# Reworked prologue of the GAT kernel: layer-norm statistics spread over smaller groups and finer steps, attention logits carried pre-multiplied by −SLOPE, the X scale folded into the column exponential, and bias and adjacency work moved earlier

A Trainium2 kernel in raw Bass, reviewed for correctness before it was run.

## The reference

~~~python
import numpy as np
import jax
import jax.numpy as jnp
def _softmax(x, axis=-1):
    return jax.nn.softmax(x, axis=axis)
def _gelu(x):
    return jax.nn.gelu(x, approximate=True)
def _silu(x):
    return jax.nn.silu(x)
def _sigmoid(x):
    return jax.nn.sigmoid(x)
def _layernorm(x, axis=-1, eps=1e-5):
    m = jnp.mean(x, axis=axis, keepdims=True)
    v = jnp.var(x, axis=axis, keepdims=True)
    return (x - m) / jnp.sqrt(v + eps)
def _scatter_add(tgt, idx, src, axis=0):
    return tgt.at[idx].add(src)
def _segment_sum(src, seg, n):
    return jax.ops.segment_sum(src, seg, n)
kernel_name = 'mk_adj_preln_d1_adj_256_5315cd'
def setup_inputs(seed: int = 0):
    np.random.seed(seed)
    _w = jnp.asarray
    def _rec_inputs():
        import jax
        import jax.numpy as jnp
        _gk = jax.random.key(seed)
        x = -0.0005207 + 1.001 * jax.random.normal(jax.random.fold_in(_gk, 1), (8192, 256), jnp.float32)
        _a = jax.random.bernoulli(jax.random.fold_in(_gk, 2), 0.00390625, (8192, 8192))
        adj = _a.astype(jnp.int32)
        return x, adj
    x, adj = _rec_inputs()
    def _L0_gnn_setup():
        import jax, jax.numpy as jnp
        import numpy as np
        N, F_IN, F_OUT = (8192, 256, 256)
        ALPHA = 0.2
        NEG = -9000000000000000.0
        key = jax.random.key(seed)
        k1, k2, k3, k4, k5 = jax.random.split(key, 5)
        h = jax.random.normal(k1, (N, F_IN), dtype=jnp.float32)
        adj = jax.random.randint(k2, (N, N), 0, 2, dtype=jnp.int32)
        W_w = jax.random.normal(k3, (F_IN, F_OUT), dtype=jnp.float32) / np.sqrt(F_IN)
        W_b = jax.random.normal(k4, (F_OUT,), dtype=jnp.float32) * 0.01
        a = jax.random.normal(k5, (2 * F_OUT, 1), dtype=jnp.float32) / np.sqrt(2 * F_OUT)
        return {'h': h, 'adj': adj, 'W_w': W_w, 'W_b': W_b, 'a': a}
    _L0_gnn_all = _L0_gnn_setup()
    _L0_gnn_in = {k: v for k, v in _L0_gnn_all.items() if k in ('W_w', 'W_b', 'a', )}
    del _L0_gnn_all
    return {
        "x": x,
        "adj": adj,
        "L0_gnn_W_w": _L0_gnn_in["W_w"],
        "L0_gnn_W_b": _L0_gnn_in["W_b"],
        "L0_gnn_a": _L0_gnn_in["a"],
    }
def reference(x, adj, L0_gnn_W_w, L0_gnn_W_b, L0_gnn_a):
    import jax
    import jax.numpy as jnp
    def _L0_gnn_ref(h, adj, W_w, W_b, a):
        import jax, jax.numpy as jnp
        import numpy as np
        N, F_IN, F_OUT = (8192, 256, 256)
        ALPHA = 0.2
        NEG = -9000000000000000.0
        Wh = h @ W_w + W_b
        a1 = a[:F_OUT, 0]
        a2 = a[F_OUT:, 0]
        e = jax.nn.leaky_relu((Wh @ a1)[:, None] + (Wh @ a2)[None, :], negative_slope=ALPHA)
        attention = jnp.where(adj > 0, e, NEG)
        attention = jax.nn.softmax(attention, axis=1)
        h_prime = attention @ Wh
        return h_prime
    h = jnp.maximum(_layernorm(x, axis=-1), 0.0)
    x = x + _L0_gnn_ref(h, adj, L0_gnn_W_w, L0_gnn_W_b, L0_gnn_a)
    return x
_drawn_inputs = setup_inputs
def setup_inputs(seed=0):
    import zlib
    import numpy as np
    out = dict(_drawn_inputs(seed))
    spreads = {}
    factors = {'L0_gnn_W_b': 6.633}
    for name, (base, spread) in spreads.items():
        noise = np.random.default_rng([zlib.crc32(name.encode()), seed]).standard_normal(out[name].shape)
        drawn = base * np.exp(spread * noise) if base else spread * noise
        out[name] = jnp.asarray(drawn.astype(out[name].dtype))
    for name, factor in factors.items():
        out[name] = (out[name] * factor).astype(out[name].dtype)
    return out
~~~

## The kernel before

This version passed the check below.

~~~python
import concourse.bass as bass
from concourse import mybir
from contextlib import ExitStack
F32 = mybir.dt.float32
F16 = mybir.dt.float16
BF16 = mybir.dt.bfloat16
I32 = mybir.dt.int32
U8 = mybir.dt.uint8
ALU = mybir.AluOpType
ACT = mybir.ActivationFunctionType
AX = mybir.AxisListType
P = 128
QP = 32
NQ = P // QP
SLOPE = 0.2
EPS = 1e-5
EXPONENT = 0x7F800000
HEADROOM = 2.0 ** 11
TOP_WEIGHT = 2.0 ** -2
SCALE = 2.0 ** 14
TINY = 2.0 ** -100
RSQRT_SEED = float(0x5F3759DF)
ROOT_ABOVE = float(0x1FC00000)
def gat_layer(nc, x, adj, W_w, W_b, a, out):
    N, F = x.shape
    F1 = F + 1
    F2 = F + 2
    NB = N // P
    R = 1024
    NS = N // R
    M = R // P
    H = M // 2
    NC = 4
    Y = NB // NC
    CW = Y // 4
    NI = Y // 2
    NK = NB // 2
    SETS = 8
    SQ = R // QP // SETS
    NSET = NC * SETS
    R8 = 12
    RING = 4
    KF = F // P
    PAIRS = NB // 2
    WH = 6
    EARLY = 8
    TURNED = 4
    GROUPS = [(0, 0, 1, 0), (0, 1, 2, 4), (0, 2, 4, 8), (1, 0, 2, Y), (1, 2, 4, Y + 8), (2, 0, 4, 2 * Y), (3, 0, 4, 3 * Y)]
    STATS_AT = [None, None, (0, 2), (2, 2), (5, 2), (8, 4), (14, 4)]
    XG = Y
    x_cols = x.rearrange("(a k w c e) f -> a k c w (e f)", a=NQ, k=NC, w=CW, c=QP)
    x_rows = x.rearrange("(s h m p) f -> s h p m f", h=2, m=H, p=P)
    out_rows = out.rearrange("(s h m p) f -> s h p m f", h=2, m=H, p=P)
    adj_v = adj.rearrange("(s n q r) (a k j) -> s n k a r q j", n=SETS, q=SQ, r=QP, a=NQ, k=NC)
    q_dram = nc.dram_tensor("q_rows", [NS, R], F32)
    q_store = q_dram.ap().rearrange("s r -> (s r)").rearrange("(a z c e) -> a c z e", a=NQ, z=NC * CW, c=QP)
    ctx = ExitStack()
    with ctx:
        def sb(name, shape, dt):
            return ctx.enter_context(nc.sbuf_tensor(name, shape, dt))
        def sem(name):
            return ctx.enter_context(nc.semaphore(name))
        X = sb("X", [P, NB, F2], F32)
        X16 = X[:, :, :].bitcast(F16).rearrange("p b (k f) -> p b k f", k=2)
        rows8 = sb("adj_rows8", [P, R8, SQ, 4 * QP * CW], U8)
        cols8 = sb("adj_cols8", [P, 2, CW, R, 4], U8)
        xr = sb("xr", [P, 2, H, F], F32)
        tiny = sb("tiny", [P, P], BF16)
        mean = sb("mean_wh", [P, F2], F16)
        r_j = sb("r_j", [P, NB], F32)
        r_2 = r_j[:, :].rearrange("p (k e) -> p k e", e=2)
        c_j = sb("c_j", [P, NB], F32)
        sigma = sb("sigma", [P, NB // 2], F32)
        rden = sb("rden", [P, M], F32)
        EB = 2 * RING
        work = sb("work", [P, 2 * RING * R + EB * R + R], F32)
        Wt = work[:, 0:2 * RING * R].rearrange("p (u e i) -> p u e i", u=RING, e=2)
        Et = work[:, 2 * RING * R:(2 * RING + EB) * R].bitcast(F16).rearrange("p (b k i) -> p b k i", b=EB, k=2)
        q_odd = sb("q_odd", [P, R], F32)
        q_bc = [work[:, (2 * RING + EB) * R:], q_odd[:, :]]
        x_in = work[:, 0:NB * F].rearrange("p (b f) -> p b f", b=NB)
        scratch = xr[:, :, :, :].rearrange("p k m f -> p (k m f)")
        hT = scratch[:, 0:512].rearrange("p (k f) -> p k f", k=2)
        ones = scratch[:, 512:640]
        a_row = scratch[:, 640:1152].rearrange("p (n f) -> p n f", n=2)
        hb = scratch[:, 640:896]
        prod = scratch[:, 1152:1408]
        st = scratch[:, 1408:1504].rearrange("p (n v) -> p n v", n=XG)
        mv = scratch[:, 1504:1536].rearrange("p (n v) -> p n v", n=XG)
        var = scratch[:, 1536:1552]
        newt = scratch[:, 1552:1568]
        rstd = scratch[:, 1568:1632]
        shift = scratch[:, 1632:1696]
        mean_hi = scratch[:, 1696:1824].bitcast(F16)
        s_t = scratch[:, 1824:1952].rearrange("p (b n) -> p b n", n=2)
        t_top = scratch[:, 1952:1984]
        t_fac = scratch[:, 1984:2016]
        h_sum = sb("h_sum", [P, F], F32)
        mean_f = sb("mean_f", [P, F], F32)
        Wx = q_odd[:, 0:KF * F2].rearrange("p (k f) -> p k f", k=KF)
        bias = q_odd[:, KF * F2:(KF + 1) * F2]
        ident = q_odd[:, (KF + 1) * F2:(KF + 1) * F2 + P]
        t_j = sb("t_j", [P, NB], F32)
        z_j = sb("z_j", [P, NB], F32)
        q_j = sb("q_j", [P, NB], F32)
        ext = sb("ext", [P, 2], F32)
        top = sb("top", [P, 2], F32)
        sc = sb("sc", [P, 32], F32)
        GROUP = [max(g for g in range(len(GROUPS)) if GROUPS[g][3] <= b) for b in range(NB)]
        acc = ctx.enter_context(nc.psum_tensor("acc", [P, M, 512], F32))
        ps_hT = [acc[:, 0, :], acc[:, 1, :]]
        ps_wh = acc[:, 2:2 + WH, :]
        ps_sum = acc[:, 7, 0:1]
        ps_top = acc[:, 0, :]
        ps_mean = acc[:, 1, :]
        ps_hb = acc[:, 2, :]
        s_par = sem("params_loaded")
        s_bias = sem("bias_loaded")
        s_x = [sem(f"x_loaded{k}") for k in range(len(GROUPS))]
        s_rows = [sem(f"adj_loaded{k}") for k in range(R8)]
        s_q0 = sem("first_q_stored")
        s_qst = sem("q_stored")
        s_q = sem("q_loaded")
        s_xr = [sem(f"x_rows_loaded{k}") for k in range(2)]
        s_xb = [sem(f"x_rows_and_bias{k}") for k in range(2)]
        s_out = [sem(f"out_stored{k}") for k in range(2)]
        s_ident = sem("ident_step")
        s_ones = sem("ones_ready")
        s_wsq = sem("w_squares_in_partition")
        s_wa = sem("w_a_ready")
        s_sq = sem("squares_in_psum")
        s_sqr = sem("squares_read")
        s_bound = sem("bound_ready")
        s_chain = sem("vector_chain")
        s_bn = sem("bn_step")
        s_norm = sem("norm_factors_ready")
        s_h = sem("h_ready")
        s_ht = sem("h_transposed")
        s_hT = [sem("hT_even_ready"), sem("hT_odd_ready")]
        s_hsum = sem("h_summed")
        s_whp = sem("wh_in_psum")
        s_st = sem("s_t_read")
        s_tt = sem("greater_t_ready")
        s_cexp = sem("column_exps_ready")
        s_c = sem("column_factors_ready")
        s_xhi = sem("x_hi_ready")
        s_X = sem("X_ready")
        s_den = sem("denominator_columns_ready")
        s_ext = sem("extremes_ready")
        s_extT = sem("extremes_transposed")
        s_dg = sem("extremes_on_diagonal")
        s_top = sem("extremes_of_all_ready")
        s_zt = sem("exponents_ready")
        s_exp = sem("exps_ready")
        s_qn = sem("q_ready")
        s_rf = sem("r_and_sigma_ready")
        s_col = sem("h_sums_in_psum")
        s_hb = sem("mean_h_ready")
        s_tot = sem("mean_wh_in_psum")
        s_mean = sem("mean_wh_ready")
        s_T = sem("adj_transposed")
        s_W = sem("products_ready")
        s_M = sem("weights_ready")
        s_H = sem("weights_hi_ready")
        s_E = sem("weights_split")
        s_pe = sem("units_multiplied")
        s_fin = sem("acc_complete")
        s_rden = sem("rden_ready")
        s_ev = sem("acc_read")
        NPE = NK - 3
        block = ctx.enter_context(nc.Block())
        @block.sync
        def _(sp):
            def load_x(g):
                k, lo, hi, b = GROUPS[g]
                xk = x_in[:, k * Y:(k + 1) * Y, :].rearrange("p (w e) f -> p w (e f)", e=4)
                for q in range(NQ):
                    sp.dma_start(xk[QP * q:QP * (q + 1), lo:hi], x_cols[q, k][:, lo:hi]).then_inc(s_x[g], 16)
            load_x(0)
            for k in range(KF):
                sp.dma_start(Wx[:, k, 0:F], W_w[k * P:(k + 1) * P, :]).then_inc(s_par, 16)
            for k in range(2):
                sp.dma_start(a_row[:, k, :], a[k * F:(k + 1) * F, :].rearrange("f o -> o f").broadcast_to([P, F])).then_inc(s_par, 16)
            sp.dma_start(bias[:, 0:F], W_b.rearrange("(o f) -> o f", o=1).broadcast_to([P, F])).then_inc(s_bias, 16)
            for g in range(1, len(GROUPS)):
                load_x(g)
            def load_q(s):
                sp.dma_start(q_bc[s % 2], q_dram.ap()[s:s + 1, :].broadcast_to([P, R])).then_inc(s_q, 16)
            def load_xr(s, half):
                sp.dma_start(xr[:, half], x_rows[s, half]).then_inc(s_xr[half], 16)
            def store(s, half):
                sp.dma_start(out_rows[s, half], xr[:, half]).then_inc(s_out[half], 16)
            def store_q(q, lo, hi, done):
                sp.dma_start(q_store[q][:, lo:hi], q_j[QP * q:QP * (q + 1), 4 * lo:4 * hi].rearrange("p (z e) -> p z e", e=4)).then_inc(done, 16)
            NZ = NC * CW
            sp.wait_ge(s_qn, 1)
            store_q(0, 0, NZ // 2, s_q0)
            sp.wait_ge(s_q0, 16)
            load_q(0)
            store_q(0, NZ // 2, NZ, s_qst)
            for q in range(1, NQ):
                store_q(q, 0, NZ, s_qst)
            sp.wait_ge(s_qst, 16 * NQ)
            sp.wait_ge(s_X, NB)
            sp.wait_ge(s_mean, 1)
            for s in range(NS):
                if s + 1 < NS:
                    sp.wait_ge(s_W, NK * s + 1)
                    load_q(s + 1)
                if s:
                    for half in range(2):
                        sp.wait_ge(s_ev, M * s - H * (1 - half))
                        store(s - 1, half)
                for half in range(2):
                    if s:
                        sp.wait_ge(s_out[half], 16 * s)
                    load_xr(s, half)
            for half in range(2):
                sp.wait_ge(s_ev, M * NS - H * (1 - half))
                store(NS - 1, half)
            for half in range(2):
                sp.wait_ge(s_out[half], 16 * NS)
        @block.gpsimd
        def _(pool):
            nc.gpsimd.memset(ident, 0.0).then_inc(s_ident, 1)
            pool.wait_ge(s_ident, 1)
            nc.gpsimd.affine_select(out=ident, in_=ident, compare_op=ALU.not_equal, fill=1.0, base=0,
                                    pattern=[[-1, P]], channel_multiplier=1).then_inc(s_ident, 1)
            def add_h(b):
                pool.wait_ge(s_h, b + 1)
                if b > 1:
                    pool.wait_ge(s_hsum, b - 1)
                first = x_in[:, 0, :] if b == 1 else h_sum[:, :]
                nc.gpsimd.tensor_tensor(h_sum[:, :], first, x_in[:, b, :], ALU.add).then_inc(s_hsum, 1)
            def load_quadrant(n, q):
                s, k, m = n // NSET, n % NSET // SETS, n % SETS
                pool.dma_start(rows8[QP * q:QP * (q + 1), n % R8], adj_v[s, m, k, q]).then_inc(s_rows[n % R8], 16)
            def load_adj(n):
                if n >= R8:
                    pool.wait_ge(s_T, n - R8 + 1)
                for q in range(NQ):
                    load_quadrant(n, q)
            def add_bias(s, half):
                pool.wait_ge(s_xr[half], 16 * s + 16)
                pool.dma_start(xr[:, half], W_b.rearrange("(o m f) -> o m f", o=1, m=1).broadcast_to([P, H, F]),
                               accum_op=ALU.add).then_inc(s_xb[half], 16)
            for b in range(1, NB):
                add_h(b)
                if EARLY <= b < EARLY + NQ * SETS:
                    load_quadrant(*divmod(b - EARLY, NQ))
            pool.wait_ge(s_q, 16)
            for n in range(SETS, NSET * NS):
                load_adj(n)
                if n % NSET == 2 * R8 + 3:
                    for half in range(2):
                        add_bias(n // NSET, half)
        @block.scalar
        def _(act):
            act.wait_ge(s_ones, 1)
            nc.scalar.activation(sc[:, 20:21], ones[:, 0:1], ACT.Exp)
            act.wait_ge(s_par, 16 * (KF + 2))
            nc.scalar.activation(prod, Wx[:, 0, 0:F], ACT.Square, accum_out=sc[:, 0:1])
            nc.scalar.activation(X[:, NB - 3, 0:F], Wx[:, 1, 0:F], ACT.Square, accum_out=sc[:, 1:2]).then_inc(s_wsq, 1)
            def normalise(b):
                act.wait_ge(s_norm, GROUP[b] + 1)
                nc.scalar.activation(x_in[:, b, :], x_in[:, b, :], ACT.Relu, scale=rstd[:, b:b + 1],
                                     bias=shift[:, b:b + 1]).then_inc(s_h, 1)
            def copy_hT(b):
                act.wait_ge(s_ht, b + 1)
                if b >= 2:
                    act.wait_ge(s_whp, b - 1)
                nc.scalar.copy(hT[:, 0, :], ps_hT[0][:, 0:F]).then_inc(s_hT[0], 1)
            def column_exps(p):
                act.wait_ge(s_tt, p + 1)
                nc.scalar.activation(c_j[:, 2 * p:2 * p + 2], s_t[:, 2 * p:2 * p + 2, 1], ACT.Exp, scale=SLOPE,
                                     bias=t_top[:, p:p + 1]).then_inc(s_cexp, 1)
            def x_high(b):
                act.wait_ge(s_c, b // 2 + 1)
                nc.scalar.mul(X16[:, b, 0, 0:F], ps_wh[:, b % WH, 0:F], c_j[:, b:b + 1]).then_inc(s_xhi, 1)
            normalise(0)
            normalise(1)
            copy_hT(0)
            normalise(2)
            for p in range(PAIRS + 1):
                if p >= 2:
                    x_high(2 * p - 4)
                    x_high(2 * p - 3)
                if 2 * p + 3 < NB:
                    normalise(2 * p + 3)
                if p >= 1:
                    column_exps(p - 1)
                if 2 * p + 2 < NB:
                    copy_hT(2 * p + 2)
                if 2 * p + 4 < NB:
                    normalise(2 * p + 4)
            def product(g, i):
                s, k = g // NC, NI * (g % NC) + i
                if k == 0:
                    act.wait_ge(s_q, 16 * s + 16)
                before = NK * s + k - RING
                if before >= 0:
                    act.wait_ge(s_E, before + 1)
                for e in range(2):
                    ins = nc.scalar.mul(Wt[:, i % RING, e, :], q_bc[s % 2], r_j[:, 2 * k + e:2 * k + e + 1])
                ins.then_inc(s_W, 1)
            def high(g, i):
                s, k = g // NC, NI * (g % NC) + i
                act.wait_ge(s_M, NK * s + k + 1)
                before = NK * s + k - RING
                if before >= 0:
                    row, u = before // NK, before % NK
                    if u >= NK - 2:
                        act.wait_ge(s_fin, M * row + M)
                    else:
                        act.wait_ge(s_pe, NPE * row + max(u, 1))
                at = 2 * (i % RING)
                nc.scalar.mul(Et[:, at:at + 2, 0, :], Wt[:, i % RING], SCALE).then_inc(s_H, 1)
            act.wait_ge(s_zt, 1)
            nc.scalar.activation(q_j[:, :], z_j[:, :], ACT.Exp, scale=1.0 - SLOPE)
            nc.scalar.activation(sc[:, 9:10], sc[:, 5:6], ACT.Exp, scale=1.0 - SLOPE).then_inc(s_exp, 1)
            act.wait_ge(s_zt, 2)
            nc.scalar.activation(r_j[:, :], t_j[:, :], ACT.Exp, scale=1.0 - SLOPE)
            nc.scalar.activation(t_fac, t_top, ACT.Exp, scale=-1.0, bias=sc[:, 13:14]).then_inc(s_exp, 1)
            x_high(NB - 2)
            x_high(NB - 1)
            act.wait_ge(s_rf, 1)
            def between_rows(g):
                product(g, 5)
                high(g, 2)
            product(0, 0)
            product(0, 1)
            high(0, 0)
            product(0, 2)
            high(0, 1)
            product(0, 3)
            product(0, 4)
            for g in range(NC * NS):
                for i in range(NI):
                    later, at = divmod(NI * g + i + RING, NI)
                    if g == 0 and i == 0:
                        continue
                    if g and g % NC == 0 and i == 1:
                        between_rows(g)
                    if g and g % NC == 0 and i in (1, 2):
                        if i == 2:
                            high(g, 3)
                            product(g, 6)
                        continue
                    after, turn = divmod(NI * g + i + 1, NI)
                    if after < NC * NS:
                        high(after, turn)
                    if later < NC * NS:
                        product(later, at)
        @block.vector
        def _(dve):
            steps = [0]
            def step(ins):
                steps[0] += 1
                ins.then_inc(s_chain, 1)
                dve.wait_ge(s_chain, steps[0])
            nc.vector.memset(ones, 1.0).then_inc(s_ones, 1)
            nc.vector.memset(tiny[:, :], TINY)
            step(nc.vector.memset(mean[:, :], 0.0))
            def stats(g, lo, hi):
                b = GROUPS[g][3]
                dve.wait_ge(s_x[g], 16 * NQ)
                for n in range(lo, hi):
                    nc.vector.bn_stats(st[:, n, :], x_in[:, b + n, :]).then_inc(s_bn, 1)
            def of_group(g):
                k, lo, hi, b = GROUPS[g]
                return b, 4 * (hi - lo)
            def variance(g):
                b, n = of_group(g)
                dve.wait_ge(s_bn, b + n)
                for i in range(n):
                    ins = nc.vector.bn_aggr(mv[:, i, :], st[:, i, :])
                step(ins)
                step(nc.vector.tensor_scalar(var[:, 0:n], mv[:, 0:n, 1], EPS, None, ALU.add))
            def guess(g):
                b, n = of_group(g)
                step(nc.vector.tensor_scalar(rstd[:, b:b + n].bitcast(I32), var[:, 0:n].bitcast(I32), -0.5, RSQRT_SEED, ALU.mult, ALU.add))
            def root(g):
                b, n = of_group(g)
                a, y = newt[:, 0:n], rstd[:, b:b + n]
                step(nc.vector.scalar_tensor_tensor(out=a, in0=y, scalar=-0.5, in1=y, op0=ALU.mult, op1=ALU.mult))
                step(nc.vector.tensor_tensor(a, a, var[:, 0:n], ALU.mult))
                step(nc.vector.scalar_tensor_tensor(out=y, in0=a, scalar=1.5, in1=y, op0=ALU.add, op1=ALU.mult))
            def shifts(g):
                b, n = of_group(g)
                nc.vector.scalar_tensor_tensor(out=shift[:, b:b + n], in0=mv[:, 0:n, 0], scalar=-1.0, in1=rstd[:, b:b + n],
                                               op0=ALU.mult, op1=ALU.mult).then_inc(s_norm, 1)
                dve.wait_ge(s_norm, g + 1)
            def copy_hT(b):
                dve.wait_ge(s_ht, b + 1)
                if b >= 2:
                    dve.wait_ge(s_whp, b - 1)
                nc.vector.tensor_copy(hT[:, 1, :], ps_hT[1][:, 0:F]).then_inc(s_hT[1], 1)
            def read_s_t(p):
                dve.wait_ge(s_whp, 2 * p + 2)
                at = 2 * p % WH
                nc.vector.tensor_copy(s_t[:, 2 * p:2 * p + 2, :], ps_wh[:, at:at + 2, F:F2]).then_inc(s_st, 1)
            def greater_t(p):
                dve.wait_ge(s_st, p + 1)
                nc.vector.tensor_scalar(t_top[:, p:p + 1], s_t[:, 2 * p, 1:2], s_t[:, 2 * p + 1, 1:2], -SLOPE,
                                        ALU.max, ALU.mult).then_inc(s_tt, 1)
            def scale_columns(p):
                dve.wait_ge(s_cexp, p + 1)
                c = c_j[:, 2 * p:2 * p + 2]
                nc.vector.tensor_scalar(c, c, sc[:, 8:9], 2.0, ALU.mult, ALU.mult).then_inc(s_c, 1)
            def x_low(b):
                dve.wait_ge(s_xhi, b + 1)
                nc.vector.scalar_tensor_tensor(out=X16[:, b, 1, 0:F], in0=ps_wh[:, b % WH, 0:F], scalar=c_j[:, b:b + 1],
                                               in1=X16[:, b, 0, 0:F], op0=ALU.mult, op1=ALU.subtract).then_inc(s_X, 1)
            def inverse_power(o, v, top_value):
                step(nc.vector.tensor_scalar(o.bitcast(I32), v.bitcast(I32), EXPONENT, EXPONENT, ALU.bitwise_and, ALU.bitwise_xor))
                step(nc.vector.tensor_scalar(o, o, top_value, None, ALU.mult))
            def first_groups():
                stats(0, 0, 4)
                variance(0)
                guess(0)
                for n in range(3):
                    root(0)
                shifts(0)
                dve.wait_ge(s_par, 16 * (KF + 2))
                for k in range(KF):
                    for n in range(2):
                        ins = nc.vector.tensor_tensor_reduce(out=X[:, NB - 1 - n, 0:F], in0=Wx[:, k, 0:F], in1=a_row[:, n, :],
                                                             scale=1.0, scalar=0.0, op0=ALU.mult, op1=ALU.add,
                                                             accum_out=Wx[:, k, F + n:F + n + 1])
                        if n:
                            ins.then_inc(s_wa, 1)
                            dve.wait_ge(s_wa, k + 1)
                stats(1, 0, 4)
                variance(1)
                guess(1)
                for n in range(3):
                    root(1)
                shifts(1)
                dve.wait_ge(s_wsq, 1)
                nc.vector.tensor_tensor(sc[:, 16:17], sc[:, 0:1], sc[:, 1:2], ALU.add).then_inc(s_bound, 1)
            def bounds():
                dve.wait_ge(s_sq, 1)
                nc.vector.tensor_copy(sc[:, 2:3], ps_sum).then_inc(s_sqr, 1)
                dve.wait_ge(s_sqr, 1)
                step(nc.vector.tensor_scalar(sc[:, 3:4].bitcast(I32), sc[:, 2:3].bitcast(I32), 0.5, ROOT_ABOVE, ALU.mult, ALU.add))
                step(nc.vector.tensor_scalar(sc[:, 3:4], sc[:, 3:4], float(F) ** 0.5, 1.0, ALU.mult, ALU.max))
                inverse_power(sc[:, 8:9], sc[:, 3:4], HEADROOM)
            def norms(p, place):
                for g in range(2, len(GROUPS)):
                    at, turns = STATS_AT[g]
                    n = p - at
                    if place == 0 and 0 <= n < turns:
                        stats(g, 4 * n, 4 * n + 4)
                    if place == 0 and n == turns:
                        variance(g)
                    if place == 1 and n == turns:
                        guess(g)
                        root(g)
                    if place == 2 and n == turns:
                        root(g)
                    if place == 3 and n == turns:
                        root(g)
                        shifts(g)
            def pair(p):
                copy_hT(2 * p + 1)
                if p >= 1:
                    read_s_t(p - 1)
                norms(p, 0)
                if p >= 1:
                    greater_t(p - 1)
                norms(p, 1)
                if p >= 2:
                    x_low(2 * p - 4)
                norms(p, 2)
                if p >= 2:
                    x_low(2 * p - 3)
                norms(p, 3)
                if p >= 1:
                    scale_columns(p - 1)
            def transpose(g, m):
                n = SETS * g + m
                dve.wait_ge(s_rows[n % R8], 16 * NQ * (n // R8 + 1))
                if g > 1:
                    dve.wait_ge(s_M, NI * (g - 1))
                rows = cols8[:, g % 2, :, m * SQ * QP:(m + 1) * SQ * QP, :].rearrange("p w i e -> p w (i e)").bitcast(I32)
                nc.vector.transpose(rows.rearrange("p w (q r) -> p q w r", q=SQ),
                                    rows8[:, n % R8].bitcast(I32).rearrange("p q (w c) -> p q w c", w=CW)).then_inc(s_T, 1)
            first_groups()
            for p in range(PAIRS):
                pair(p)
                if p == 0:
                    bounds()
                if p >= PAIRS - TURNED:
                    transpose(0, p - PAIRS + TURNED)
            read_s_t(PAIRS - 1)
            dve.wait_ge(s_st, PAIRS)
            t_in = s_t[:, :, 1]
            nc.vector.tensor_reduce(ext[:, 0:1], t_in, AX.X, ALU.max)
            step(nc.vector.tensor_reduce(sc[:, 4:5], t_in, AX.X, ALU.min))
            nc.vector.tensor_scalar(ext[:, 1:2], sc[:, 4:5], -1.0, None, ALU.mult).then_inc(s_ext, 1)
            greater_t(PAIRS - 1)
            dve.wait_ge(s_bias, 16)
            for n in range(2):
                ins = nc.vector.tensor_tensor_reduce(out=X[:, NB - 1 - n, 0:F], in0=bias[:, 0:F], in1=a_row[:, n, :],
                                                     scale=1.0, scalar=0.0, op0=ALU.mult, op1=ALU.add,
                                                     accum_out=bias[:, F + n:F + n + 1])
            step(ins)
            step(nc.vector.tensor_tensor(sc[:, 24:25], bias[:, F:F + 1], bias[:, F + 1:F + 2], ALU.add))
            dve.wait_ge(s_extT, 1)
            step(nc.vector.tensor_reduce(sc[0:2, 21:22], ps_top[0:2, 0:P], AX.X, ALU.max))
            nc.vector.tensor_scalar(sc[0:2, 22:24], ident[0:2, 0:2], sc[0:2, 21:22], None, ALU.mult).then_inc(s_dg, 1)
            x_low(NB - 4)
            dve.wait_ge(s_top, 1)
            step(nc.vector.tensor_copy(top[:, :], ps_top[:, P:P + 2]))
            step(nc.vector.tensor_scalar(sc[:, 10:11], top[:, 0:1], -1.0, None, ALU.mult))
            nc.vector.tensor_scalar(sc[:, 5:6], top[:, 0:1], top[:, 1:2], None, ALU.add)
            step(nc.vector.tensor_scalar(z_j[:, :], s_t[:, :, 0], sc[:, 24:25], sc[:, 10:11], ALU.add, ALU.max))
            nc.vector.tensor_scalar(z_j[:, :], z_j[:, :], top[:, 1:2], top[:, 1:2], ALU.min, ALU.subtract).then_inc(s_zt, 1)
            nc.vector.tensor_scalar(sc[:, 13:14], top[:, 0:1], -SLOPE, None, ALU.mult)
            nc.vector.tensor_scalar(t_j[:, :], t_in, top[:, 1:2], None, ALU.add).then_inc(s_zt, 1)
            scale_columns(PAIRS - 1)
            dve.wait_ge(s_exp, 1)
            inverse_power(sc[:, 14:15], sc[:, 9:10], TOP_WEIGHT)
            nc.vector.tensor_scalar(q_j[:, :], q_j[:, :], sc[:, 14:15], None, ALU.mult).then_inc(s_qn, 1)
            dve.wait_ge(s_exp, 2)
            nc.vector.tensor_scalar(sigma[:, :], t_fac, sc[:, 14:15], None, ALU.mult)
            for e in range(2):
                ins = nc.vector.tensor_tensor(r_2[:, :, e], r_2[:, :, e], t_fac, ALU.mult)
            ins.then_inc(s_rf, 1)
            dve.wait_ge(s_rf, 1)
            x_low(NB - 3)
            x_low(NB - 2)
            x_low(NB - 1)
            dve.wait_ge(s_col, 1)
            nc.vector.tensor_scalar(hb, ps_hb[:, 0:F], 1.0 / N, None, ALU.mult).then_inc(s_hb, 1)
            dve.wait_ge(s_c, PAIRS)
            step(nc.vector.tensor_copy(X16[:, :, 0, F], c_j[:, :]))
            nc.vector.tensor_tensor(X16[:, :, 1, F], c_j[:, :], X16[:, :, 0, F], ALU.subtract).then_inc(s_den, 1)
            for m in range(TURNED, SETS):
                transpose(0, m)
            dve.wait_ge(s_tot, 1)
            nc.vector.tensor_copy(mean[0:1, F:F1], sc[0:1, 8:9])
            step(nc.vector.tensor_scalar(mean_f[:, :], ps_mean[:, 0:F], sc[:, 8:9], None, ALU.mult))
            step(nc.vector.tensor_copy(mean_hi, mean_f[:, :]))
            nc.vector.tensor_copy(mean[0:1, 0:F], mean_hi[0:1, :])
            nc.vector.tensor_tensor(mean[QP:QP + 1, 0:F], mean_f[QP:QP + 1, :], mean_hi[QP:QP + 1, :], ALU.subtract).then_inc(s_mean, 1)
            def weights(g, i):
                k = NI * (g % NC) + i
                dve.wait_ge(s_W, NI * g + i + 1)
                dve.wait_ge(s_T, SETS * (g + 1))
                edges = cols8[:, g % 2, i // 2, :, 2 * (i % 2):2 * (i % 2) + 2].rearrange("p i e -> p e i")
                slot = Wt[:, i % RING]
                nc.vector.scalar_tensor_tensor(out=slot, in0=slot, scalar=sigma[:, k:k + 1], in1=edges,
                                               op0=ALU.max, op1=ALU.min).then_inc(s_M, 1)
            def low(g, i):
                dve.wait_ge(s_H, NI * g + i + 1)
                at = 2 * (i % RING)
                nc.vector.scalar_tensor_tensor(out=Et[:, at:at + 2, 1, :], in0=Wt[:, i % RING], scalar=SCALE,
                                               in1=Et[:, at:at + 2, 0, :], op0=ALU.mult, op1=ALU.subtract).then_inc(s_E, 1)
            def finish(s, half):
                lo = H * half
                dve.wait_ge(s_fin, M * s + (lo + H))
                dve.wait_ge(s_xb[half], 16 * s + 16)
                nc.vector.reciprocal(rden[:, lo:lo + H], acc[:, lo:lo + H, F]).then_inc(s_rden, 1)
                dve.wait_ge(s_rden, 2 * s + (half + 1))
                for m in range(lo, lo + H):
                    nc.vector.scalar_tensor_tensor(out=xr[:, half, m - lo, :], in0=acc[:, m, 0:F], scalar=rden[:, m:m + 1],
                                                   in1=xr[:, half, m - lo, :], op0=ALU.mult, op1=ALU.add).then_inc(s_ev, 1)
            def turn(g, m):
                if g + 1 < NC * NS:
                    transpose(g + 1, m)
            def chunk(g):
                for i in range(NI - 1):
                    weights(g, i + 1)
                    low(g, i)
                    turn(g, i)
                turn(g, NI - 1)
                if g + 1 < NC * NS:
                    weights(g + 1, 0)
                low(g, NI - 1)
            def chunk_after_last(g):
                weights(g, 1)
                low(g, 0)
                turn(g, 0)
                weights(g, 2)
                low(g, 1)
                weights(g, 3)
                turn(g, 1)
                finish(g // NC - 1, 0)
                weights(g, 4)
                finish(g // NC - 1, 1)
                weights(g, 5)
                low(g, 2)
                turn(g, 2)
                low(g, 3)
                weights(g, 6)
                turn(g, 3)
                low(g, 4)
                turn(g, 4)
                weights(g, 7)
                low(g, 5)
                turn(g, 5)
                low(g, 6)
                turn(g, 6)
                turn(g, 7)
                weights(g + 1, 0)
                low(g, 7)
            weights(0, 0)
            for g in range(NC * NS):
                if g and g % NC == 0:
                    chunk_after_last(g)
                else:
                    chunk(g)
            for half in range(2):
                finish(NS - 1, half)
        @block.tensor
        def _(pe):
            pe.wait_ge(s_ident, 2)
            def transpose_h(b):
                k = b % 2
                pe.wait_ge(s_h, b + 1)
                if b >= 2:
                    pe.wait_ge(s_hT[k], b // 2)
                for c in range(KF):
                    ins = nc.tensor.transpose(ps_hT[k][:, c * P:(c + 1) * P], x_in[:, b, c * P:(c + 1) * P], ident)
                ins.then_inc(s_ht, 1)
            def project(b):
                k = b % 2
                pe.wait_ge(s_hT[k], b // 2 + 1)
                if b >= WH:
                    pe.wait_ge(s_X, b - WH + 1)
                for c in range(KF):
                    ins = nc.tensor.matmul(ps_wh[:, b % WH, 0:F2], hT[:, k, c * P:(c + 1) * P], Wx[:, c, :],
                                           start=(c == 0), stop=(c == KF - 1))
                ins.then_inc(s_whp, 1)
            transpose_h(0)
            transpose_h(1)
            pe.wait_ge(s_wa, KF)
            project(0)
            transpose_h(2)
            project(1)
            pe.wait_ge(s_ones, 1)
            pe.wait_ge(s_bound, 1)
            nc.tensor.matmul(ps_sum, ones, sc[:, 16:17], start=True, stop=True).then_inc(s_sq, 1)
            for b in range(2, NB - 1):
                transpose_h(b + 1)
                if b == 5:
                    pe.wait_ge(s_sqr, 1)
                project(b)
            project(NB - 1)
            pe.wait_ge(s_ext, 1)
            nc.tensor.matmul(ps_top[0:2, 0:P], ext[:, :], ident, start=True, stop=True).then_inc(s_extT, 1)
            pe.wait_ge(s_dg, 1)
            nc.tensor.matmul(ps_top[:, P:P + 2], ones[0:2, :], sc[0:2, 22:24], start=True, stop=True).then_inc(s_top, 1)
            pe.wait_ge(s_hsum, NB - 1)
            pe.wait_ge(s_X, NB - 3)
            for c in range(KF):
                ins = nc.tensor.matmul(ps_hb[:, c * P:(c + 1) * P], h_sum[:, c * P:(c + 1) * P], ones, start=True, stop=True)
            ins.then_inc(s_col, 1)
            pe.wait_ge(s_hb, 1)
            for c in range(KF):
                ins = nc.tensor.matmul(ps_mean[:, 0:F], hb[:, c * P:(c + 1) * P], Wx[:, c, 0:F], start=(c == 0), stop=(c == 1))
            ins.then_inc(s_tot, 1)
            pe.wait_ge(s_mean, 1)
            pe.wait_ge(s_X, NB)
            pe.wait_ge(s_den, 1)
            def part(m, k, e, n, last=False):
                return nc.tensor.matmul(acc[:, m, 0:F1], Et[:, 2 * (k % RING) + e, 1 if n == 2 else 0, m * P:(m + 1) * P],
                                        X16[:, 2 * k + e, 1 if n == 1 else 0, 0:F1], start=False, stop=last)
            def start(m):
                nc.tensor.matmul(acc[:, m, 0:F1], tiny[:, :], mean[:, 0:F1], start=True, stop=False)
            def first_units(s):
                pe.wait_ge(s_E, NK * s + 2)
                for m in range(M):
                    pe.wait_ge(s_ev, M * s + (m + 1 - M))
                    start(m)
                    for k in range(2):
                        for e in range(2):
                            for n in range(3):
                                ins = part(m, k, e, n)
                ins.then_inc(s_pe, 1)
            def unit(s, k):
                pe.wait_ge(s_E, NK * s + (k + 1))
                for e in range(2):
                    for m in range(M):
                        for n in range(3):
                            ins = part(m, k, e, n)
                return ins
            def last_units(s):
                pe.wait_ge(s_E, NK * s + NK)
                for m in range(M):
                    for k in range(NK - 2, NK):
                        for e in range(2):
                            for n in range(3):
                                ins = part(m, k, e, n, k == NK - 1 and e == 1 and n == 2)
                    ins.then_inc(s_fin, 1)
            for m in range(M):
                start(m)
            unit(0, 0)
            unit(0, 1).then_inc(s_pe, 1)
            for s in range(NS):
                if s:
                    first_units(s)
                for k in range(2, NK - 2):
                    unit(s, k).then_inc(s_pe, 1)
                last_units(s)
_INS = ["x", "adj", "L0_gnn_W_w", "L0_gnn_W_b", "L0_gnn_a"]
def kernel(**inputs):
    import numpy as np
    import concourse.bacc as bacc
    from concourse.bass_utils import run_bass_kernel_spmd
    nc = bacc.Bacc("TRN2", target_bir_lowering=False, num_devices=1)
    arrays, args = {}, []
    for name in _INS:
        arr = np.ascontiguousarray(inputs[name])
        arrays[f"in_{name}"] = arr
        args.append(nc.dram_tensor(f"in_{name}", arr.shape, mybir.dt.from_np(arr.dtype), kind="ExternalInput").ap())
    out = nc.dram_tensor("out", arrays["in_x"].shape, F32, kind="ExternalOutput").ap()
    gat_layer(nc, *args, out)
    r = run_bass_kernel_spmd(nc, [arrays], core_ids=[0])
    return r.results[0]["out"]
~~~

## The change

The change takes work off the Vector engine's critical path before the main loop. Layer-norm groups become at most eight blocks, and for the later groups their statistics, variances and Newton steps are spread in small steps between the other Vector instructions of the pairs. The two logit columns of `Wx` are built already multiplied by −SLOPE, and the logarithm of the X scale is added to the exponent's bias. The exponential on the Scalar engine therefore yields the finished column factor, and `scale_columns` and its semaphore disappear. The bias dot products and all eight first adjacency transposes now run inside the pair loop rather than in the serial tail.

~~~diff
--- before.py
+++ after.py
@@ -1,7 +1,8 @@
 import concourse.bass as bass
 from concourse import mybir
 from contextlib import ExitStack
+from math import log
 F32 = mybir.dt.float32
 F16 = mybir.dt.float16
 BF16 = mybir.dt.bfloat16
 I32 = mybir.dt.int32
@@ -12,8 +13,9 @@
 P = 128
 QP = 32
 NQ = P // QP
 SLOPE = 0.2
+GAIN = (1.0 - SLOPE) / SLOPE
 EPS = 1e-5
 EXPONENT = 0x7F800000
 HEADROOM = 2.0 ** 11
 TOP_WEIGHT = 2.0 ** -2
@@ -43,11 +45,11 @@
     KF = F // P
     PAIRS = NB // 2
     WH = 6
     EARLY = 8
-    TURNED = 4
-    GROUPS = [(0, 0, 1, 0), (0, 1, 2, 4), (0, 2, 4, 8), (1, 0, 2, Y), (1, 2, 4, Y + 8), (2, 0, 4, 2 * Y), (3, 0, 4, 3 * Y)]
-    STATS_AT = [None, None, (0, 2), (2, 2), (5, 2), (8, 4), (14, 4)]
+    GROUPS = [(0, 0, 1, 0), (0, 1, 2, 4)] + [(b // Y, b % Y // 4, b % Y // 4 + 2, b) for b in range(8, NB, 8)]
+    STATS_AT = [None, None, (0, 2), (2, 2)] + [(4 * g - 12, 4) for g in range(4, 9)]
+    STEPS = 12
     XG = Y
     x_cols = x.rearrange("(a k w c e) f -> a k c w (e f)", a=NQ, k=NC, w=CW, c=QP)
     x_rows = x.rearrange("(s h m p) f -> s h p m f", h=2, m=H, p=P)
     out_rows = out.rearrange("(s h m p) f -> s h p m f", h=2, m=H, p=P)
@@ -129,8 +131,9 @@
         s_wsq = sem("w_squares_in_partition")
         s_wa = sem("w_a_ready")
         s_sq = sem("squares_in_psum")
         s_sqr = sem("squares_read")
+        s_lnx = sem("scale_of_x_ready")
         s_bound = sem("bound_ready")
         s_chain = sem("vector_chain")
         s_bn = sem("bn_step")
         s_norm = sem("norm_factors_ready")
@@ -140,10 +143,11 @@
         s_hsum = sem("h_summed")
         s_whp = sem("wh_in_psum")
         s_st = sem("s_t_read")
         s_tt = sem("greater_t_ready")
+        s_root = sem("root_steps")
+        s_var = sem("variances_ready")
         s_cexp = sem("column_exps_ready")
-        s_c = sem("column_factors_ready")
         s_xhi = sem("x_hi_ready")
         s_X = sem("X_ready")
         s_den = sem("denominator_columns_ready")
         s_ext = sem("extremes_ready")
@@ -180,11 +184,11 @@
             for k in range(KF):
                 sp.dma_start(Wx[:, k, 0:F], W_w[k * P:(k + 1) * P, :]).then_inc(s_par, 16)
             for k in range(2):
                 sp.dma_start(a_row[:, k, :], a[k * F:(k + 1) * F, :].rearrange("f o -> o f").broadcast_to([P, F])).then_inc(s_par, 16)
-            sp.dma_start(bias[:, 0:F], W_b.rearrange("(o f) -> o f", o=1).broadcast_to([P, F])).then_inc(s_bias, 16)
             for g in range(1, len(GROUPS)):
                 load_x(g)
+            sp.dma_start(bias[:, 0:F], W_b.rearrange("(o f) -> o f", o=1).broadcast_to([P, F])).then_inc(s_bias, 16)
             def load_q(s):
                 sp.dma_start(q_bc[s % 2], q_dram.ap()[s:s + 1, :].broadcast_to([P, R])).then_inc(s_q, 16)
             def load_xr(s, half):
                 sp.dma_start(xr[:, half], x_rows[s, half]).then_inc(s_xr[half], 16)
@@ -271,12 +275,12 @@
                     act.wait_ge(s_whp, b - 1)
                 nc.scalar.copy(hT[:, 0, :], ps_hT[0][:, 0:F]).then_inc(s_hT[0], 1)
             def column_exps(p):
                 act.wait_ge(s_tt, p + 1)
-                nc.scalar.activation(c_j[:, 2 * p:2 * p + 2], s_t[:, 2 * p:2 * p + 2, 1], ACT.Exp, scale=SLOPE,
+                nc.scalar.activation(c_j[:, 2 * p:2 * p + 2], s_t[:, 2 * p:2 * p + 2, 1], ACT.Exp, scale=-1.0,
                                      bias=t_top[:, p:p + 1]).then_inc(s_cexp, 1)
             def x_high(b):
-                act.wait_ge(s_c, b // 2 + 1)
+                act.wait_ge(s_cexp, b // 2 + 1)
                 nc.scalar.mul(X16[:, b, 0, 0:F], ps_wh[:, b % WH, 0:F], c_j[:, b:b + 1]).then_inc(s_xhi, 1)
             normalise(0)
             normalise(1)
             copy_hT(0)
@@ -315,12 +319,12 @@
                         act.wait_ge(s_pe, NPE * row + max(u, 1))
                 at = 2 * (i % RING)
                 nc.scalar.mul(Et[:, at:at + 2, 0, :], Wt[:, i % RING], SCALE).then_inc(s_H, 1)
             act.wait_ge(s_zt, 1)
-            nc.scalar.activation(q_j[:, :], z_j[:, :], ACT.Exp, scale=1.0 - SLOPE)
-            nc.scalar.activation(sc[:, 9:10], sc[:, 5:6], ACT.Exp, scale=1.0 - SLOPE).then_inc(s_exp, 1)
+            nc.scalar.activation(q_j[:, :], z_j[:, :], ACT.Exp, scale=-GAIN)
+            nc.scalar.activation(sc[:, 9:10], sc[:, 5:6], ACT.Exp, scale=GAIN).then_inc(s_exp, 1)
             act.wait_ge(s_zt, 2)
-            nc.scalar.activation(r_j[:, :], t_j[:, :], ACT.Exp, scale=1.0 - SLOPE)
+            nc.scalar.activation(r_j[:, :], t_j[:, :], ACT.Exp, scale=-GAIN)
             nc.scalar.activation(t_fac, t_top, ACT.Exp, scale=-1.0, bias=sc[:, 13:14]).then_inc(s_exp, 1)
             x_high(NB - 2)
             x_high(NB - 1)
             act.wait_ge(s_rf, 1)
@@ -364,33 +368,41 @@
             def stats(g, lo, hi):
                 b = GROUPS[g][3]
                 dve.wait_ge(s_x[g], 16 * NQ)
                 for n in range(lo, hi):
-                    nc.vector.bn_stats(st[:, n, :], x_in[:, b + n, :]).then_inc(s_bn, 1)
+                    nc.vector.bn_stats(st[:, b % XG + n, :], x_in[:, b + n, :]).then_inc(s_bn, 1)
             def of_group(g):
                 k, lo, hi, b = GROUPS[g]
                 return b, 4 * (hi - lo)
-            def variance(g):
+            def variances(g, lo, hi):
                 b, n = of_group(g)
-                dve.wait_ge(s_bn, b + n)
-                for i in range(n):
-                    ins = nc.vector.bn_aggr(mv[:, i, :], st[:, i, :])
-                step(ins)
-                step(nc.vector.tensor_scalar(var[:, 0:n], mv[:, 0:n, 1], EPS, None, ALU.add))
-            def guess(g):
+                dve.wait_ge(s_bn, b + hi)
+                for i in range(lo, hi):
+                    ins = nc.vector.bn_aggr(mv[:, b % XG + i, :], st[:, b % XG + i, :])
+                ins.then_inc(s_var, hi - lo)
+            def root_step(g, k):
                 b, n = of_group(g)
-                step(nc.vector.tensor_scalar(rstd[:, b:b + n].bitcast(I32), var[:, 0:n].bitcast(I32), -0.5, RSQRT_SEED, ALU.mult, ALU.add))
-            def root(g):
-                b, n = of_group(g)
-                a, y = newt[:, 0:n], rstd[:, b:b + n]
-                step(nc.vector.scalar_tensor_tensor(out=a, in0=y, scalar=-0.5, in1=y, op0=ALU.mult, op1=ALU.mult))
-                step(nc.vector.tensor_tensor(a, a, var[:, 0:n], ALU.mult))
-                step(nc.vector.scalar_tensor_tensor(out=y, in0=a, scalar=1.5, in1=y, op0=ALU.add, op1=ALU.mult))
-            def shifts(g):
-                b, n = of_group(g)
-                nc.vector.scalar_tensor_tensor(out=shift[:, b:b + n], in0=mv[:, 0:n, 0], scalar=-1.0, in1=rstd[:, b:b + n],
-                                               op0=ALU.mult, op1=ALU.mult).then_inc(s_norm, 1)
-                dve.wait_ge(s_norm, g + 1)
+                a, v, y = newt[:, 0:n], var[:, 0:n], rstd[:, b:b + n]
+                mean_x, var_x = mv[:, b % XG:b % XG + n, 0], mv[:, b % XG:b % XG + n, 1]
+                if k == 0:
+                    dve.wait_ge(s_var, b + n)
+                    ins = nc.vector.tensor_scalar(v, var_x, EPS, None, ALU.add)
+                else:
+                    dve.wait_ge(s_root, (STEPS - 1) * g + k)
+                    if k == 1:
+                        ins = nc.vector.tensor_scalar(y.bitcast(I32), v.bitcast(I32), -0.5, RSQRT_SEED, ALU.mult, ALU.add)
+                    elif k == STEPS - 1:
+                        nc.vector.scalar_tensor_tensor(out=shift[:, b:b + n], in0=mean_x, scalar=-1.0, in1=y,
+                                                       op0=ALU.mult, op1=ALU.mult).then_inc(s_norm, 1)
+                        dve.wait_ge(s_norm, g + 1)
+                        return
+                    elif k % 3 == 2:
+                        ins = nc.vector.scalar_tensor_tensor(out=a, in0=y, scalar=-0.5, in1=y, op0=ALU.mult, op1=ALU.mult)
+                    elif k % 3 == 0:
+                        ins = nc.vector.tensor_tensor(a, a, v, ALU.mult)
+                    else:
+                        ins = nc.vector.scalar_tensor_tensor(out=y, in0=a, scalar=1.5, in1=y, op0=ALU.add, op1=ALU.mult)
+                ins.then_inc(s_root, 1)
             def copy_hT(b):
                 dve.wait_ge(s_ht, b + 1)
                 if b >= 2:
                     dve.wait_ge(s_whp, b - 1)
@@ -400,84 +412,88 @@
                 at = 2 * p % WH
                 nc.vector.tensor_copy(s_t[:, 2 * p:2 * p + 2, :], ps_wh[:, at:at + 2, F:F2]).then_inc(s_st, 1)
             def greater_t(p):
                 dve.wait_ge(s_st, p + 1)
-                nc.vector.tensor_scalar(t_top[:, p:p + 1], s_t[:, 2 * p, 1:2], s_t[:, 2 * p + 1, 1:2], -SLOPE,
-                                        ALU.max, ALU.mult).then_inc(s_tt, 1)
-            def scale_columns(p):
-                dve.wait_ge(s_cexp, p + 1)
-                c = c_j[:, 2 * p:2 * p + 2]
-                nc.vector.tensor_scalar(c, c, sc[:, 8:9], 2.0, ALU.mult, ALU.mult).then_inc(s_c, 1)
+                nc.vector.tensor_scalar(t_top[:, p:p + 1], s_t[:, 2 * p, 1:2], s_t[:, 2 * p + 1, 1:2], sc[:, 12:13],
+                                        ALU.min, ALU.add).then_inc(s_tt, 1)
             def x_low(b):
                 dve.wait_ge(s_xhi, b + 1)
                 nc.vector.scalar_tensor_tensor(out=X16[:, b, 1, 0:F], in0=ps_wh[:, b % WH, 0:F], scalar=c_j[:, b:b + 1],
                                                in1=X16[:, b, 0, 0:F], op0=ALU.mult, op1=ALU.subtract).then_inc(s_X, 1)
             def inverse_power(o, v, top_value):
                 step(nc.vector.tensor_scalar(o.bitcast(I32), v.bitcast(I32), EXPONENT, EXPONENT, ALU.bitwise_and, ALU.bitwise_xor))
                 step(nc.vector.tensor_scalar(o, o, top_value, None, ALU.mult))
+            def norms_at_once(g):
+                b, n = of_group(g)
+                variances(g, 0, n)
+                for k in range(STEPS):
+                    root_step(g, k)
             def first_groups():
                 stats(0, 0, 4)
-                variance(0)
-                guess(0)
-                for n in range(3):
-                    root(0)
-                shifts(0)
+                norms_at_once(0)
                 dve.wait_ge(s_par, 16 * (KF + 2))
                 for k in range(KF):
                     for n in range(2):
                         ins = nc.vector.tensor_tensor_reduce(out=X[:, NB - 1 - n, 0:F], in0=Wx[:, k, 0:F], in1=a_row[:, n, :],
-                                                             scale=1.0, scalar=0.0, op0=ALU.mult, op1=ALU.add,
+                                                             scale=-SLOPE, scalar=0.0, op0=ALU.mult, op1=ALU.add,
                                                              accum_out=Wx[:, k, F + n:F + n + 1])
                         if n:
                             ins.then_inc(s_wa, 1)
                             dve.wait_ge(s_wa, k + 1)
-                stats(1, 0, 4)
-                variance(1)
-                guess(1)
-                for n in range(3):
-                    root(1)
-                shifts(1)
                 dve.wait_ge(s_wsq, 1)
                 nc.vector.tensor_tensor(sc[:, 16:17], sc[:, 0:1], sc[:, 1:2], ALU.add).then_inc(s_bound, 1)
+                stats(1, 0, 4)
+                norms_at_once(1)
             def bounds():
                 dve.wait_ge(s_sq, 1)
                 nc.vector.tensor_copy(sc[:, 2:3], ps_sum).then_inc(s_sqr, 1)
                 dve.wait_ge(s_sqr, 1)
                 step(nc.vector.tensor_scalar(sc[:, 3:4].bitcast(I32), sc[:, 2:3].bitcast(I32), 0.5, ROOT_ABOVE, ALU.mult, ALU.add))
                 step(nc.vector.tensor_scalar(sc[:, 3:4], sc[:, 3:4], float(F) ** 0.5, 1.0, ALU.mult, ALU.max))
-                inverse_power(sc[:, 8:9], sc[:, 3:4], HEADROOM)
-            def norms(p, place):
+                inverse_power(sc[:, 8:9], sc[:, 3:4], 2.0 * HEADROOM)
+                nc.vector.tensor_scalar(sc[:, 12:13], sc[:, 8:9].bitcast(I32), log(2.0) * 2.0 ** -23, -127.0 * log(2.0), ALU.mult, ALU.add).then_inc(s_lnx, 1)
+                dve.wait_ge(s_lnx, 1)
+            def norms(p, turn):
                 for g in range(2, len(GROUPS)):
                     at, turns = STATS_AT[g]
+                    each = 8 // turns
                     n = p - at
-                    if place == 0 and 0 <= n < turns:
-                        stats(g, 4 * n, 4 * n + 4)
-                    if place == 0 and n == turns:
-                        variance(g)
-                    if place == 1 and n == turns:
-                        guess(g)
-                        root(g)
-                    if place == 2 and n == turns:
-                        root(g)
-                    if place == 3 and n == turns:
-                        root(g)
-                        shifts(g)
+                    if turn == 0 and 1 <= n < turns + (g > 2):
+                        variances(g, each * n - each, each * n)
+                    if turn == 1 and 0 <= n < turns:
+                        stats(g, each * n, each * n + each // 2)
+                    if turn == 2 and 0 <= n < turns:
+                        stats(g, each * n + each // 2, each * n + each)
+                    if g == 2 and turn == 4 and n == turns - 1:
+                        variances(g, each * n, each * n + each)
+                        for k in range(STEPS):
+                            root_step(g, k)
+                    step_now = 5 * (n - turns) + turn
+                    if g > 2 and 0 <= step_now < STEPS:
+                        root_step(g, step_now)
             def pair(p):
                 copy_hT(2 * p + 1)
+                norms(p, 0)
                 if p >= 1:
                     read_s_t(p - 1)
-                norms(p, 0)
+                norms(p, 1)
                 if p >= 1:
                     greater_t(p - 1)
-                norms(p, 1)
+                norms(p, 2)
                 if p >= 2:
                     x_low(2 * p - 4)
-                norms(p, 2)
+                norms(p, 3)
                 if p >= 2:
                     x_low(2 * p - 3)
-                norms(p, 3)
-                if p >= 1:
-                    scale_columns(p - 1)
+                norms(p, 4)
+            def bias_s_t():
+                dve.wait_ge(s_bias, 16)
+                for n in range(2):
+                    ins = nc.vector.tensor_tensor_reduce(out=X[:, NB - 1 - n, 0:F], in0=bias[:, 0:F], in1=a_row[:, n, :],
+                                                         scale=-SLOPE, scalar=0.0, op0=ALU.mult, op1=ALU.add,
+                                                         accum_out=bias[:, F + n:F + n + 1])
+                step(ins)
+                step(nc.vector.tensor_tensor(sc[:, 24:25], bias[:, F:F + 1], bias[:, F + 1:F + 2], ALU.add))
             def transpose(g, m):
                 n = SETS * g + m
                 dve.wait_ge(s_rows[n % R8], 16 * NQ * (n // R8 + 1))
                 if g > 1:
@@ -489,37 +505,32 @@
             for p in range(PAIRS):
                 pair(p)
                 if p == 0:
                     bounds()
-                if p >= PAIRS - TURNED:
-                    transpose(0, p - PAIRS + TURNED)
+                if p == PAIRS - SETS - 1:
+                    bias_s_t()
+                if p >= PAIRS - SETS:
+                    transpose(0, p - PAIRS + SETS)
             read_s_t(PAIRS - 1)
             dve.wait_ge(s_st, PAIRS)
             t_in = s_t[:, :, 1]
             nc.vector.tensor_reduce(ext[:, 0:1], t_in, AX.X, ALU.max)
             step(nc.vector.tensor_reduce(sc[:, 4:5], t_in, AX.X, ALU.min))
             nc.vector.tensor_scalar(ext[:, 1:2], sc[:, 4:5], -1.0, None, ALU.mult).then_inc(s_ext, 1)
             greater_t(PAIRS - 1)
-            dve.wait_ge(s_bias, 16)
-            for n in range(2):
-                ins = nc.vector.tensor_tensor_reduce(out=X[:, NB - 1 - n, 0:F], in0=bias[:, 0:F], in1=a_row[:, n, :],
-                                                     scale=1.0, scalar=0.0, op0=ALU.mult, op1=ALU.add,
-                                                     accum_out=bias[:, F + n:F + n + 1])
-            step(ins)
-            step(nc.vector.tensor_tensor(sc[:, 24:25], bias[:, F:F + 1], bias[:, F + 1:F + 2], ALU.add))
+            x_low(NB - 4)
             dve.wait_ge(s_extT, 1)
             step(nc.vector.tensor_reduce(sc[0:2, 21:22], ps_top[0:2, 0:P], AX.X, ALU.max))
             nc.vector.tensor_scalar(sc[0:2, 22:24], ident[0:2, 0:2], sc[0:2, 21:22], None, ALU.mult).then_inc(s_dg, 1)
-            x_low(NB - 4)
+            x_low(NB - 3)
             dve.wait_ge(s_top, 1)
             step(nc.vector.tensor_copy(top[:, :], ps_top[:, P:P + 2]))
             step(nc.vector.tensor_scalar(sc[:, 10:11], top[:, 0:1], -1.0, None, ALU.mult))
             nc.vector.tensor_scalar(sc[:, 5:6], top[:, 0:1], top[:, 1:2], None, ALU.add)
             step(nc.vector.tensor_scalar(z_j[:, :], s_t[:, :, 0], sc[:, 24:25], sc[:, 10:11], ALU.add, ALU.max))
-            nc.vector.tensor_scalar(z_j[:, :], z_j[:, :], top[:, 1:2], top[:, 1:2], ALU.min, ALU.subtract).then_inc(s_zt, 1)
-            nc.vector.tensor_scalar(sc[:, 13:14], top[:, 0:1], -SLOPE, None, ALU.mult)
-            nc.vector.tensor_scalar(t_j[:, :], t_in, top[:, 1:2], None, ALU.add).then_inc(s_zt, 1)
-            scale_columns(PAIRS - 1)
+            nc.vector.tensor_scalar(z_j[:, :], z_j[:, :], top[:, 1:2], top[:, 0:1], ALU.min, ALU.add).then_inc(s_zt, 1)
+            nc.vector.tensor_scalar(sc[:, 13:14], sc[:, 12:13], top[:, 1:2], None, ALU.subtract)
+            nc.vector.tensor_scalar(t_j[:, :], t_in, top[:, 0:1], None, ALU.subtract).then_inc(s_zt, 1)
             dve.wait_ge(s_exp, 1)
             inverse_power(sc[:, 14:15], sc[:, 9:10], TOP_WEIGHT)
             nc.vector.tensor_scalar(q_j[:, :], q_j[:, :], sc[:, 14:15], None, ALU.mult).then_inc(s_qn, 1)
             dve.wait_ge(s_exp, 2)
@@ -527,18 +538,15 @@
             for e in range(2):
                 ins = nc.vector.tensor_tensor(r_2[:, :, e], r_2[:, :, e], t_fac, ALU.mult)
             ins.then_inc(s_rf, 1)
             dve.wait_ge(s_rf, 1)
-            x_low(NB - 3)
             x_low(NB - 2)
             x_low(NB - 1)
             dve.wait_ge(s_col, 1)
             nc.vector.tensor_scalar(hb, ps_hb[:, 0:F], 1.0 / N, None, ALU.mult).then_inc(s_hb, 1)
-            dve.wait_ge(s_c, PAIRS)
+            dve.wait_ge(s_cexp, PAIRS)
             step(nc.vector.tensor_copy(X16[:, :, 0, F], c_j[:, :]))
             nc.vector.tensor_tensor(X16[:, :, 1, F], c_j[:, :], X16[:, :, 0, F], ALU.subtract).then_inc(s_den, 1)
-            for m in range(TURNED, SETS):
-                transpose(0, m)
             dve.wait_ge(s_tot, 1)
             nc.vector.tensor_copy(mean[0:1, F:F1], sc[0:1, 8:9])
             step(nc.vector.tensor_scalar(mean_f[:, :], ps_mean[:, 0:F], sc[:, 8:9], None, ALU.mult))
             step(nc.vector.tensor_copy(mean_hi, mean_f[:, :]))
~~~

## The check

The check is the build for the chip, then a run in the instruction-level simulator with its race detector on. The run must end, and the outputs must be finite and agree with the reference within bounds. The ways it can end:

A. it passes
B. a data race: two accesses to the same memory (SBUF, PSUM or DRAM) that nothing orders, a PSUM bank conflict among them
C. a semaphore race: a wait that different increments can meet, or an increment or clear that is not ordered with a wait and can change what the wait sees
D. deadlock or hang: instructions wait on each other for ever, whether the build finds the cycle, the simulator stops, or the run times out
E. NaN or inf turns up in an output or on the way
F. wrong values: finite, but they differ from the reference by more than the check allows
G. a read of memory that was never written or still holds another tile's data, or an access out of bounds
H. the build refuses the kernel: no space, an operand or instruction that the hardware rules do not allow, or a check of the builder such as low-precision accumulation
I. the chip stops the program with an error

## The review, before the run

**Group tables.** `GROUPS` now has nine entries starting at blocks 0, 4, 8, 16, 24, 32, 40, 48 and 56. `STATS_AT` also has nine, and `s_x` is sized by `len(GROUPS)`. `st` and `mv` have 16 slots. Groups of eight alternate between slots 8–15 and 0–7, so `b % XG + n` stays in range.

**`s_bn` and `s_var`.** Statistics run strictly in block order: group 2 in pairs 0–1, group 3 in 2–3, group 4 in 4–7, up to group 8 in 20–23. `variances(4, 0, 2)` in pair 5 waits for 26, and 24 + 2 have been issued. `s_var` rises by `hi - lo` and equals `b + n` when a group ends. Group 3 makes its last variance call in pair 4 turn 0, just before its step 0.

**`s_root`.** Steps 0 to 10 increment, and step 11 signals `s_norm` and returns. The count before step k of group g is therefore 11g + k, which matches the wait. Steps of different groups never interleave: group 3 uses pairs 4–6, group 4 pairs 8–10, group 5 pairs 12–14. The k % 3 dispatch gives three full Newton iterations, and k = 11 is caught before the remainder test.

**Reuse of `var`, `newt`, `st`, `mv`.** Step 11 waits for all root steps and then for `s_norm` before the next group writes `var`. Slots of `st` return two groups later: group 4 is aggregated by pair 8, and group 6 starts in pair 12. Group 4's mean is last read in pair 10, and group 6 writes `mv` in pair 13.

**Deadlock through `s_norm`.** In pair p, `x_low(2p-4)` needs the Scalar engine to have passed `normalise(2p+2)`. Groups starting at 8, 16, 24, 32, 40, 48 and 56 are therefore needed before that point in pairs 3, 7, 11, 15, 19, 23 and 27. They finish in pairs 1, 6, 10, 14, 18, 22 and 26.

**`c_j`.** `x_high` waits on `s_cexp`, an increment of its own engine's exponential. `x_low` follows through `s_xhi`, and the denominator copy waits for `s_cexp` at 32. No use of `s_c` remains. `sc[:, 12:13]` is written and waited on in `bounds()` after pair 0; its first reader is `greater_t(0)` in pair 1.

**PSUM.** `project(b)` still waits for `x_low(b-6)`. The moved `x_low(NB-3)` reads bank 3 while PE touches bank 0 or 2. `ps_hb` in bank 2 waits for `s_X` at 61, which means block 60 is done.

**Early transposes and bias.** Sets 0–7 load at `add_h(8)` to `add_h(39)`, long before pairs 24–31. Transposing all eight before `s_rf` also strengthens the order of `add_h` before the first writes to `Wt`. The bias products use X blocks 62 and 63 as scratch in pair 23, ordered by `step` before `x_high` reaches them.

**Algebra.** With T = −0.2t, `top` holds max T and −min T. Then q = exp(−4(Z + max T)) and r = exp(−4(T − max T)), so qr = exp(0.8(z + t)). The clamp [−max T, −min T] is the old clamp rescaled, and q stays at most 1. `t_fac` becomes exp(min T − pair min T), because `sc12` cancels against `sc13`. `2.0 * HEADROOM` replaces the removed factor 2. With a norm bound near 256, `sc8` is 32, so X stays near 8192 and fits fp16. `mean` is doubled in numerator and denominator alike.

**Logarithm.** The bits of a power of two convert exactly to fp32. The error is about 1e-5 in the exponent, shared by every column, so it cancels in the quotient.

**Least trusted.** `ins.then_inc(s_var, hi - lo)` asks for compute increments of 4 and 2, while every other compute increment in the kernel is 1. The Trainium skill's main guide lists compute semaphores as incrementing by 1, so a builder might refuse this. The carrying instruction has no wait of its own, since each call has at least two aggregations. Second is `scale=-SLOPE` in `tensor_tensor_reduce`, which must reach `accum_out`; only 1.0 was used before.

Chances: A 80, B 4, C 2, D 2, E 1, F 4, G 1, H 5, I 1.

Forecast: A.

## The result

The version passed the check. It also gave the right result on a Trainium2 chip.

## Why

No run with a part left out is shown. The earlier version, this version and the chip run all gave right results. The orderings below are read from the code, and every slip named is not run.

**The finer Newton steps.** `ins.then_inc(s_root, 1)` runs for steps 0 to 10, and step 11 returns before it. The total before step k of group g is 11g + k, which is the wait `dve.wait_ge(s_root, (STEPS - 1) * g + k)`. With `STEPS * g`, group 1's step 1 would wait for 13 while only 12 increments come earlier in the Vector program. The Vector engine would then wait on itself.

**Variance counts.** `ins.then_inc(s_var, hi - lo)` adds 4 or 2, so the sum at the end of a group equals `b + n`, as `dve.wait_ge(s_var, b + n)` asks. The build accepted these compute increments above 1, and the values are right.

**Shared slots.** `b % XG` puts groups 4 and 6 on slots 8–15. Group 4 last reads its means in pair 10, turn 1. Group 6 first writes `st` in pair 12 and `mv` in pair 13. `var` and `newt` are single buffers, but group g finishes in the pair two before group g + 1 begins its steps, for g from 3 up.

**Factors in time.** The Scalar engine reaches `normalise(56)` in its trip p = 26, before `x_high(50)` in trip 27. In the Vector program the group holding block 56 finishes in pair 26, turn 1. The first Vector wait that depends on it is `x_low(50)` in pair 27. The margin is six turns, a little over one pair: turn 2 of pair 27 is the last place before that wait. A schedule seven turns longer would put the wait ahead of the work that releases it, and the kernel would hang.

**The missing `scale_columns`.** `c_j` is now written by the Scalar engine alone. `x_high` waits on `s_cexp`. `x_low` is behind `s_xhi`. The denominator columns wait for `s_cexp` at `PAIRS`. The new bias term `sc[:, 12:13]` is written in `bounds()` after pair 0, and `greater_t(0)` runs in pair 1 because of `if p >= 1`.

**Scale and sign.** With T = −0.2t, `ALU.min` picks the greatest t of the pair, so c is at most about `sc8`. `scale=-GAIN` is −4, and −4 times −0.2 restores 0.8. Leaving `1.0 - SLOPE` there would have given a wrong slope. `t_top` enters `c_j` with a plus sign and `t_fac` with a minus sign, so its rounding cancels in each weight. The error of the logarithm is shared by all columns and leaves with the quotient. `2.0 * HEADROOM` replaces the factor 2 that `scale_columns` applied, and `mean` is doubled in both its parts.

**Earlier transposes.** `Wt` lies over the first 32 blocks of `x_in`, which `add_h` still reads on GpSimd. `product(0, 0)` and `product(0, 1)` write blocks 0–15 after `s_rf` and `s_q`, neither of which depends on `s_hsum` as PE waits for it; later products stand behind `high(0, 0)`, which depends on `s_tot` and so on `s_hsum`. The link for blocks 0–15 is `transpose(0, m)` waiting for `s_rows`, since each of those loads is issued after the wait for an earlier `add_h`. Both versions have such transposes before `s_rf`. Moving all of them behind it would have removed the only ordering found here.

**PSUM.** `x_low(NB - 3)` now runs earlier and reads bank 3. The small matmuls of that stretch write banks 0, 2 and 1, and the one into bank 2 waits for `s_X` at 61.

The evidence does not settle how much numerical margin remains, nor whether the change saves time.

## On a chip

A simulator pass leaves open the real timing of DMAs and engines. The stated chip run was right, but it covers the timings of that run only; this rests on the result.

## The review in hindsight

The forecast was right. The deciding step was counting: "The count before step k of group g is therefore 11g + k", together with the list of pairs by which each group is needed and finished. Those two closed the likeliest hang.

Its least trusted place, increments of 4 and 2 on `s_var`, was reasonable to doubt from the skill's guide. The pass shows that the build takes them. The second doubt, whether `scale=-SLOPE` reaches `accum_out`, is also answered by right values, because the exponents were rescaled to match.

Two passages could have been fuller. The review says the early transposes "strengthens the order of `add_h` before the first writes to `Wt`" without showing that, for blocks 0–15, they carry that order. On the logarithm it covers the shared error but not the rounding of `t_top` in each pair, which cancels because `t_fac` uses the same value with the opposite sign.

## What to carry to other kernels

When a block of work is cut into steps spread over a loop, write out the semaphore total before each step and the trip by which its result is first needed, in the program order of the engine that both waits and produces. When a factor is folded into an earlier stage, follow it through every place that used the old scale: here the exponents, the clamp, the headroom and the denominator. When work moves, check whether a wait inside it was also ordering something else, such as reads of a buffer about to be reused.
